# A change to a kernel

A Trainium2 kernel in raw Bass. Each change is traced through the code before it is run; then its result is given, and at the end why.

## The inputs

From the reference program:

~~~python
kernel_name = 'mk_conv_seq_d4_conv_nhwc256_r2_e030a0'
~~~

The reference program's inputs, by name, type and shape:

~~~text
x: float32 [4, 64, 128, 128]
L0_conv_w1: float32 [16, 64]
L0_conv_bn1_gamma: float32 [16]
L0_conv_bn1_beta: float32 [16]
L0_conv_bn1_mean: float32 [16]
L0_conv_bn1_var: float32 [16]
L0_conv_x_min: float32 [16, 4]
L0_conv_x_max: float32 [16, 4]
L0_conv_y_min: float32 [16, 4]
L0_conv_y_max: float32 [16, 4]
L0_conv_bn2_gamma: float32 [64]
L0_conv_bn2_beta: float32 [64]
L0_conv_bn2_mean: float32 [64]
L0_conv_bn2_var: float32 [64]
L1_conv_ln1_w: float32 [4, 64]
L1_conv_ln1_b: float32 [4, 64]
L1_conv_ln2_w: float32 [4, 64]
L1_conv_ln2_b: float32 [4, 64]
L1_conv_w1: float32 [4, 2, 64, 64]
L1_conv_w2: float32 [4, 2, 64, 64]
L1_conv_b1: float32 [4, 2, 64]
L1_conv_b2: float32 [4, 2, 64]
L1_conv_mlp_w1: float32 [4, 64, 256]
L1_conv_mlp_b1: float32 [4, 256]
L1_conv_mlp_w2: float32 [4, 256, 64]
L1_conv_mlp_b2: float32 [4, 64]
L2_conv_w1: float32 [16, 64]
L2_conv_bn1_gamma: float32 [16]
L2_conv_bn1_beta: float32 [16]
L2_conv_bn1_mean: float32 [16]
L2_conv_bn1_var: float32 [16]
L2_conv_x_min: float32 [16, 4]
L2_conv_x_max: float32 [16, 4]
L2_conv_y_min: float32 [16, 4]
L2_conv_y_max: float32 [16, 4]
L2_conv_bn2_gamma: float32 [64]
L2_conv_bn2_beta: float32 [64]
L2_conv_bn2_mean: float32 [64]
L2_conv_bn2_var: float32 [64]
L3_conv_w1: float32 [16, 64]
L3_conv_bn1_gamma: float32 [16]
L3_conv_bn1_beta: float32 [16]
L3_conv_bn1_mean: float32 [16]
L3_conv_bn1_var: float32 [16]
L3_conv_x_min: float32 [16, 4]
L3_conv_x_max: float32 [16, 4]
L3_conv_y_min: float32 [16, 4]
L3_conv_y_max: float32 [16, 4]
L3_conv_bn2_gamma: float32 [64]
L3_conv_bn2_beta: float32 [64]
L3_conv_bn2_mean: float32 [64]
L3_conv_bn2_var: float32 [64]
~~~

## The kernel

This version passes the check below. Parts that the changes do not touch are left out, as marked.

~~~python
from contextlib import ExitStack
import numpy as np
import concourse.bass as bass
from concourse import mybir
F32 = mybir.dt.float32
F16 = mybir.dt.float16
I32 = mybir.dt.int32
ALU = mybir.AluOpType
ACT = mybir.ActivationFunctionType
AX = mybir.AxisListType
P = 128
B, C = 4, 64
# ... lines 13 to 15 left out
L = 4
HID = 256
HC = HID // P
# ... lines 19 to 57 left out
def chain(eng, sem, count, ins):
    count[0] += 1
    ins.then_inc(sem, 1)
    eng.wait_ge(sem, count[0])
# ... lines 62 to 69 left out
def box_layer(nc, layer, const, w, turns, src, dst, zd, s_par, s_z_out):
    tag = f"box{layer}"
    par_before, z_before = layer * 16 * N_PAR, layer * 16 * UNITS // 4
    with ExitStack() as ctx:
# ... lines 74 to 77 left out
        def sem(name):
            return ctx.enter_context(nc.semaphore(f"{tag}_{name}"))
# ... lines 80 to 103 left out
        s_par1, s_var1, s_sqrt1, s_w1, s_bias1 = (sem(x) for x in ("par1", "var1", "sqrt1", "w1", "bias1"))
        s_par_c = sem("par_c")
        s_step, s_sqrt, s_var = (sem(x) for x in ("step", "sqrt", "var"))
        s_unit = [sem(f"unit{i}") for i in range(RING)]
        s_z_mm, s_z_dve, s_z_act = sem("z_mm"), sem("z_dve"), sem("z_act")
        s_z_first = [sem(f"z_first{b}") for b in range(B)]
        s_z_ld, s_x_ld = [sem(f"z_ld{i}") for i in range(3)], [sem(f"x_ld{i}") for i in range(3)]
        s_raw, s_clip, s_taps, s_bn2 = sem("raw"), sem("clip"), sem("taps"), sem("bn2")
        s_f1, s_h1, s_f2, s_pre, s_sum, s_relu = (sem(n) for n in ("f1", "h1", "f2", "pre", "sum", "relu"))
        s_out = [sem(f"out{i}") for i in range(4)]
        def bc(a):
            return a.partition_broadcast(P)
# ... lines 116 to 133 left out
        with nc.Block() as block:
            @block.sync
            def _(sp):
# ... lines 137 to 147 left out
                with nc.allow_non_contiguous_dma("small parameters"):
                    for i, n in enumerate(("bn1_gamma", "bn1_var")):
                        sp.dma_start(bn1r[:, i, :], bc(w[n])).then_inc(s_par1, 16)
                    for h in range(2):
                        sp.dma_start(w1t[h * C:(h + 1) * C, :], w["w1"].rearrange("k c -> c k")).then_inc(s_par1, 16)
# ... lines 153 to 178 left out
            def _(pool):
                par = [(bn2[:, i, :], bc(w[n])) for i, n in enumerate(("bn2_gamma", "bn2_beta", "bn2_mean", "bn2_var"))]
                for ax, names in enumerate((("p_max", "p_min"), ("q_max", "q_min"))):
                    for m, n in enumerate(names):
                        par.append((edges[:, ax, m, :], bc(w[n].rearrange("k n -> (k n)"))))
                par += [(delta[:, 0, :], const[DELTA_Z]), (delta[:, 1, :], const[DELTA]), (ident[:], const[IDENT])]
                assert len(par) == N_PAR
# ... lines 186 to 294 left out
            def _(act):
                with nc.allow_non_contiguous_dma("small parameters"):
                    for i, n in enumerate(("bn1_var", "bn1_gamma", "bn1_mean", "bn1_beta")):
                        act.dma_start(bn1c[:, i:i + 1], w[n].rearrange("(k a) -> k a", a=1).partition_broadcast(P // K)
# ... lines 299 to 400 left out
def box_rows(nc, layer, const, w, src, dst, zd, s_par, s_z_out):
# ... lines 402 to 404 left out
    with ExitStack() as ctx:
# ... lines 406 to 409 left out
        def sem(name):
            return ctx.enter_context(nc.semaphore(f"{tag}_{name}"))
# ... lines 412 to 433 left out
        s_par1, s_var1, s_sqrt1, s_w1, s_bias1 = (sem(n) for n in ("par1", "var1", "sqrt1", "w1", "bias1"))
        s_par_c = sem("par_c")
        s_step, s_sqrt, s_var = (sem(n) for n in ("step", "sqrt", "var"))
        s_image = [sem(f"image{t}") for t in range(UNITS)]
        s_turn, s_rows_dve, s_rows_act = sem("turn"), sem("rows_dve"), sem("rows_act")
        s_z_mm, s_z_dve, s_z_act = sem("z_mm"), sem("z_dve"), sem("z_act")
        s_z_ld = [sem(f"z_ld{i}") for i in range(3)]
        s_raw, s_clip, s_taps, s_bn2 = sem("raw"), sem("clip"), sem("taps"), sem("bn2")
        s_f1, s_h1, s_f2, s_pre, s_sum, s_relu = (sem(n) for n in ("f1", "h1", "f2", "pre", "sum", "relu"))
        s_out = [sem(f"out{i}") for i in range(4)]
        def bc(a):
            return a.partition_broadcast(P)
        with nc.Block() as block:
            @block.sync
            def _(sp):
                with nc.allow_non_contiguous_dma("small parameters"):
                    for i, n in enumerate(("bn1_gamma", "bn1_var")):
                        sp.dma_start(bn1r[:, i, :], bc(w[n])).then_inc(s_par1, 16)
                    for h in range(2):
                        sp.dma_start(w1t[h * C:(h + 1) * C, :], w["w1"].rearrange("k c -> c k")).then_inc(s_par1, 16)
# ... lines 454 to 473 left out
            def _(pool):
                par = [(bn2[:, i, :], bc(w[n])) for i, n in enumerate(("bn2_gamma", "bn2_beta", "bn2_mean", "bn2_var"))]
                for ax, names in enumerate((("p_max", "p_min"), ("q_max", "q_min"))):
                    for m, n in enumerate(names):
                        par.append((edges[:, ax, m, :], bc(w[n].rearrange("k n -> (k n)"))))
                par += [(delta[:, 0, :], const[DELTA_Z1]), (delta[:, 1, :], const[DELTA]), (ident[:], const[IDENT])]
                assert len(par) == N_PAR
# ... lines 481 to 583 left out
            def _(act):
                with nc.allow_non_contiguous_dma("small parameters"):
                    for i, n in enumerate(("bn1_var", "bn1_gamma", "bn1_mean", "bn1_beta")):
                        act.dma_start(bn1c[:, i:i + 1], w[n].rearrange("(k a) -> k a", a=1).partition_broadcast(P // K)
# ... lines 588 to 652 left out
                        pe.wait_ge(s_rows_act, 2 * u + 2)
                        pe.wait_ge(s_rows_dve, 2 * u + 2)
                        if u >= 2:
                            pe.wait_ge((s_z_dve, s_z_act)[u % 2], u // 2)
                        for j in range(4):
                            mm = nc.tensor.matmul(banks[z_banks[u % 2]][j * 2 * K:(j + 1) * 2 * K, :], w1bd[:],
                                                  rows[:, u % 2, j], start=True, stop=True)
                        mm.then_inc(s_z_mm, 1)
                def first(s):
                    k, b = divmod(s, B)
                    if b == 0:
                        pe.wait_ge(s_z_ld[k % 3], 16 * (k // 3 + 1))
                        pe.wait_ge(s_taps, k + 1)
                    if s >= 2:
                        pe.wait_ge(s_h1, s - 1)
                    nc.tensor.matmul(banks[s % 2][:], z[:, k % 3, b, :], taps[:, k % 3, 0].rearrange("p n i -> p (n i)"),
                                     start=True, stop=True).then_inc(s_f1, 1)
                def second(s):
                    k = s // B
                    if s == 1:
                        pe.wait_ge(s_z_dve, UNITS // 2)
                        pe.wait_ge(s_z_act, UNITS // 2)
                    if s >= 3:
                        pe.wait_ge(s_pre, s - 2)
                    pe.wait_ge(s_h1, s + 1)
                    for j in range(NB):
                        mm = nc.tensor.matmul(banks[2 + s % 3][:, j * P:(j + 1) * P], taps[:, k % 3, 1, j, :],
                                              half1[:, s % 2, j, :], start=True, stop=True)
                    mm.then_inc(s_f2, 1)
                first(0)
                for s in range(STEPS):
                    if s + 1 < STEPS:
                        first(s + 1)
                    second(s)
        clear(nc, [s_par1, s_par_c, s_var1, s_sqrt1, s_w1, s_bias1, s_step, s_sqrt, s_var, s_turn, s_rows_dve, s_rows_act,
                   s_z_mm, s_z_dve, s_z_act] + s_image + s_z_ld
                  + [s_raw, s_clip, s_taps, s_bn2, s_f1, s_h1, s_f2, s_pre, s_sum, s_relu] + s_out)
        nc.all_engine_barrier()
GROUPS_K = (K + 2) // 3
GROUP_STEPS = 3 * B
N_PAR = 4 + 4 + 3
N_CHUNK = 17
GROUPS = C // 4
HB = 8
BLOCKS = P // HB
SH = 2 * HB
LOADS = 4
# ... lines 700 to 706 stand in the diff
def image_of(n):
    return n // 8 * 2 + n % 2
def layer_of(n):
    return n // 2 % L
def fresh(n):
    return n < 0 or layer_of(n) == L - 1
def fresh_count(n):
    return sum(fresh(m) for m in range(-2, n) if m + 2 < RUNS)
U_INVERSE, U_FORWARD, U_SPECTRUM, U_BACKWARD, U_NEXT, U_END = 0, 4, 20, 39, 55, 59
REST_SLOTS = (3, 7, 17, 18)
FORWARD_SLOT, SPECTRUM_SLOT, BACKWARD_SLOT = 19, 23, 44
NEXT_SLOTS = (48, 49, 51, 53)
def parts_before(slot):
    if slot <= FORWARD_SLOT:
        return sum(slot > s for s in REST_SLOTS)
    if slot <= SPECTRUM_SLOT:
        return U_FORWARD + 4 * (slot - FORWARD_SLOT)
    if slot <= BACKWARD_SLOT:
        return min(U_SPECTRUM + slot - SPECTRUM_SLOT, U_BACKWARD)
    if slot <= NEXT_SLOTS[0]:
        return U_BACKWARD + 4 * (slot - BACKWARD_SLOT)
    return U_NEXT + sum(slot > s for s in NEXT_SLOTS)
def parts_in(q, s):
    return range(parts_before(4 * q + s), parts_before(4 * q + s + 1))
def chunk(i):
    return 1 if i == 0 else 4
def first_kw(i):
    return HALF if i == 0 else 4 * (i - 1)
def strip_row(k, u):
    return 112 - SH * k if u else SH * k
def block_row(q):
    return strip_row(q // 4, q // 2 % 2) + q % 2 * HB
def strip_pieces(k, u):
    if not u:
        return [(0, SH * k, SH)]
    return [(0, 113 - SH * k, SH)] if k else [(0, 113, SH - 1), (SH - 1, HALF, 1)]
def has_second(number):
    return 0 <= number < SETS * RUNS
def has_first(number):
    return 0 <= number < SETS * RUNS
FIRST_ROOT, END_ROOT = -7, SETS * RUNS - 1
def strips_of(r):
    if (r + 1) % SETS:
        order = ((1, 0, 3), (2, 0, 2), (1, 1, 1), (2, 1, 0))
    else:
        order = ((2, 0, 2), (1, 0, 1), (1, 1, 1), (2, 1, 0))
    return [(kind, u, lag) for kind, u, lag in order if (has_second(r + 1) if kind == 1 else has_first(r + 7))]
def strips_at(n, q):
    r = SETS * n + (q + 2) // 4
    lag = (1 - q) % 4
    return [(r, kind, u) for kind, u, at in strips_of(r) if at == lag] if FIRST_ROOT <= r < END_ROOT else []
def in_mag(r, kind, u):
    return (r + 1) % SETS == 0 and (kind, u) == (1, 1)
def squares_before(r, kind=None, u=None):
    n = sum(len(strips_of(m)) for m in range(FIRST_ROOT, r))
    return n if kind is None else n + [(k, v) for k, v, _ in strips_of(r)].index((kind, u))
# ... lines 763 to 785 left out
    elif j == 10:
        ins = V.scalar_tensor_tensor(out=total, in0=total, scalar=-0.5 * CUBIC ** 3, in1=v, op0=ALU.mult, op1=ALU.mult)
    else:
        ins = V.scalar_tensor_tensor(out=r, in0=total, scalar=1.5 * CUBIC, in1=r, op0=ALU.add, op1=ALU.mult)
    n[0] += 1
    return ins.then_inc(step, 1)
def afno_layers(nc, const, w, src, dst):
    with ExitStack() as ctx:
        def sb(name, shape, dtype=F32):
            return ctx.enter_context(nc.sbuf_tensor(f"a_{name}", shape, dtype))
        def sem(name):
            s = ctx.enter_context(nc.semaphore(f"a_{name}"))
            sems.append(s)
            return s
        def psum(name, cols=BANK):
            return ctx.enter_context(nc.psum_tensor(f"a_{name}", [P, cols], F32))
        sems = []
        wide = psum("wide", 2 * BANK)
        turned, result = psum("turned"), psum("result")
        bank = [psum(f"bank{i}") for i in range(4)]
        x = sb("x", [P, P, C])
        y = [sb(f"y{i}", [P, C, P]) for i in range(2)]
        g = sb("g", [P, KW, 2, C])
        iy = g[:].rearrange("p k r c -> p (k r c)")[:, 0:C * P].rearrange("p (h c) -> p h c", c=C)
        hidden = sb("hidden", [P, 2, HC, 2 * BANK])
        delta = sb("delta", [P, BANK])
        y2, yc = sb("y2", [P, 2, BANK]), sb("yc", [P, 2, BANK])
        sq = sb("sq", [P, SH, C])
        odd = sb("odd", [P, HB, C])
        upper = sb("upper", [P, C, SH])
        stage = sb("stage", [P, 2, SH, C])
        xf = sb("xf", [P, BANK])
        o1 = sb("o1", [P, BANK])
        o2 = sb("o2", [P, 3, 4, 2, C])
        mag = sb("mag", [P, 2, 4, 2, C])
        ends = sb("ends", [P, 2, 2, C])
        stat = sb("stat", [P, 4, SETS, 2, 2 * SH])
        ident, dft_w, dft_h, dft_hi, idft_e, idft_o, sym_e, sym_o = (
            sb(n, [P, P]) for n in ("ident", "dft_w", "dft_h", "dft_hi", "idft_e", "idft_o", "sym_e", "sym_o"))
        mix1_fold, mix2 = sb("mix1_fold", [P, L, P]), sb("mix2", [P, L, P])
        mix1_b, mix1_b0 = sb("mix1_b", [P, L]), sb("mix1_b0", [P, L])
        mix2_b = sb("mix2_b", [P, L, 2 * C])
        up_fold, up_b, up_b2 = sb("up_fold", [P, L, HID]), sb("up_b", [P, L, HC]), sb("up_b2", [P, L, HC])
        down, down_b = sb("down", [P, L, HC, C]), sb("down_b", [P, L])
        ln1, ln2 = sb("ln1", [P, L, 2]), sb("ln2", [P, L, 2])
        room = hidden[:].rearrange("p r j q -> p (r j q)")
        mix1, mix1_s = (room[:, i * L * P:(i + 1) * L * P].rearrange("p (l q) -> p l q", l=L) for i in range(2))
# ... lines 833 to 839 stand in the diff
        s_stage = sem("stage")
        s_step, s_act_step = sem("step"), sem("act_step")
        s_sq, s_sq_read, s_root, s_y, s_fold = (sem(n) for n in ("sq", "sq_read", "root", "y", "fold"))
        s_zero, s_fw, s_g_dve, s_g_act = (sem(n) for n in ("zero", "fw", "g_dve", "g_act"))
        s_fh, s_xf, s_mix1, s_o1, s_mix2, s_o2 = (sem(n) for n in ("fh", "xf", "mix1", "o1", "mix2", "o2"))
        s_mag, s_top, s_masked, s_sym, s_ends = (sem(n) for n in ("mag", "top", "masked", "sym", "ends"))
        s_ih, s_iy = sem("ih"), [sem("iy_dve"), sem("iy_act")]
        s_iw, s_odd, s_even, s_x, s_x_up = (sem(n) for n in ("iw", "odd", "even", "x", "x_up"))
        s_y2, s_tr, s_yc, s_up, s_hid, s_down, s_delta, s_back, s_res = (
            sem(n) for n in ("y2", "tr", "yc", "up", "hid", "down", "delta", "back", "res"))
        def four(a):
            return a.rearrange("p (a b) -> p a b", a=4)
        def rows(a):
            return a.rearrange("p (h c) -> p h c", c=C)
        def squares_of(r, kind, u):
            return mag[:].rearrange("p t k r c -> p (t k r) c") if in_mag(r, kind, u) else sq[:]
        def spilled(k, u, n):
            return 16 * (n + 1) * len(strip_pieces(k, u))
        def staged(k, u, n):
            i = fresh_count(n)
            return 16 * (SETS * i + k + 1 + (i + 1 if u else 0))
        def strip_of(n, k, u):
            row = strip_row(k, u)
            return stage[:, u] if fresh(n) else x[:, row:row + SH]
        def copy_spectrum(i, copy, negate, eng, step, count):
            ps, cs = four(bank[i % 4]), slice(4 * i, 4 * i + 4)
            re, im = ps[:, :, 0:KW].rearrange("p c k -> p k c"), ps[:, :, KW:P].rearrange("p c k -> p k c")
            copy(g[HALF:P, 1:KW - 1, 0, cs], im[HALF:P])
            chain(eng, step, count, negate(g[HALF:P, :, 1, cs], re[HALF:P]))
            copy(g[0:HALF + 1, :, 0, cs], re[0:HALF + 1])
            return copy(g[0:HALF + 1, 1:KW - 1, 1, cs], im[0:HALF + 1])
        def periods():
            for n in range(-2, RUNS + 1):
                for q in range(BLOCKS if n < RUNS else 2):
                    yield n, q
        def parts(n, q, s, inverse, forward, spectrum, backward):
            for u in parts_in(q, s):
                if u < U_FORWARD:
                    if 0 <= n < RUNS:
                        inverse(n, INVERSES // 2 + u)
                elif 0 <= n + 1 < RUNS:
                    if u < U_SPECTRUM:
                        forward(n + 1, u - U_FORWARD)
                    elif u < U_BACKWARD:
                        spectrum(n + 1, u - U_SPECTRUM)
                    elif u < U_NEXT:
                        backward(n + 1, u - U_BACKWARD)
                    else:
                        inverse(n + 1, u - U_NEXT)
        with nc.Block() as block:
# ... lines 890 to 976 left out
                    G.tensor_tensor(to, strip_of(n, k, u).rearrange("p h c -> p c h"), std.broadcast_to([P, C, SH]),
                                    ALU.mult).then_inc(s_y, 1)
                def fold(n, k, half):
                    number, m = SETS * (n + 2) + k, SH if k else SH - 1
                    yn, here = y[n % 2], slice(113 - SH * k, 113 - SH * k + m)
                    mirrored = slice(P - here.start, P - here.stop, -1)
                    if half == 0:
                        pool.wait_ge(s_y, 2 * number + 2)
                        if k == 0:
                            G.tensor_copy(yn[:, :, HALF:HALF + 1], upper[:, :, SH - 1:SH])
                        G.tensor_tensor(yn[:, :, here], yn[:, :, mirrored], upper[:, :, 0:m], ALU.subtract)
                    else:
                        G.tensor_tensor(yn[:, :, mirrored], yn[:, :, mirrored], upper[:, :, 0:m], ALU.add
                                        ).then_inc(s_fold, 1)
                def spectrum(n, t):
                    for j in ((t - 3,) if t < N_CHUNK + 1 else (t - 3, t - 2)):
                        if 0 <= j < N_CHUNK:
                            masked(n, j)
                def masked(n, j):
                    before, mask = N_CHUNK * n, mag[:, j % 2, :, 0]
                    kw, lo = first_kw(j), 1 if j < 2 else 0
                    pool.wait_ge(s_top, 2 * (before + j + 1))
                    if j < 2:
                        ins = G.tensor_tensor(ends[:, 1 - j], o2[:, j % 3, 0], mask[:, 0:1].broadcast_to([P, 2, C]), ALU.mult)
                    if j > 0:
                        for r in range(2):
                            to = slice(r * HALF + kw + lo, r * HALF + kw + 4)
                            ins = G.tensor_tensor(y[n % 2][:, :, to].rearrange("p c k -> p k c"), o2[:, j % 3, lo:4, r],
                                                  mask[:, lo:4], ALU.mult)
                    ins.then_inc(s_masked, 1)
                for n, q in periods():
                    Q = BLOCKS * n + q
                    m, k = (n, q // 4 - 1) if q >= 4 else (n - 1, SETS - 1)
                    comes = -2 <= m and m + 2 < RUNS
                    for s in range(4):
                        parts(n, q, s, inverse, other, spectrum, other)
                        if s == 0 and 0 <= Q + 2 < BLOCKS * RUNS:
                            normalise(Q + 2)
                        late = 1 if q == 10 else 0
                        if s - late in (0, 2) and comes:
                            if q % 4 == 2:
                                next_y(m, k, s // 2)
                            if q % 4 == 3:
                                fold(m, k, s // 2)
            @block.vector
            def _(dve):
# ... lines 1023 to 1029 stand in the diff
                    V.tensor_scalar(mix1_s[:, l], mix1[:, l], ln1[:, l, 0:1], None, ALU.mult)
                    V.tensor_scalar(up_s[:, l], up[:, l], ln2[:, l, 0:1], None, ALU.mult).then_inc(s_wscaled, 1)
                for l in range(L):
                    dve.wait_ge(s_wfold, l + 1)
                    V.tensor_copy(mix1_fold[:, l], bank[l][:, 0:P])
                    V.tensor_copy(up_fold[:, l], bank[l][:, P:P + HID])
                    V.scalar_tensor_tensor(out=mix1_b0[:, l:l + 1], in0=bank[l][:, P + HID:P + HID + 1], scalar=float(P),
                                           in1=mix1_b[:, l:l + 1], op0=ALU.mult, op1=ALU.add)
                    V.tensor_tensor(up_b2[:, l], bank[l][:, P + HID + 1:P + HID + 1 + HC], up_b[:, l], ALU.add
                                    ).then_inc(s_wready, 1)
                def inverse(n, j):
                    ev, od = rows(bank[2 * (j % 2)]), rows(bank[2 * (j % 2) + 1])
                    here, lo, m = slice(HB * j, HB * j + HB), 120 - HB * j, HB if j else HB - 1
                    if j % 2 == 0:
                        for u in range(2):
                            dve.wait_ge(s_reload[j + u], spilled(j // 2, u, n))
                    dve.wait_ge(s_iw, INVERSES * n + j + 1)
                    V.tensor_tensor(x[:, here], ev, x[:, here], ALU.add)
                    V.tensor_tensor(x[:, lo:lo + m], ev[:, ::-1][:, 0:m], x[:, lo:lo + m], ALU.add).then_inc(s_even, 1)
                    dve.wait_ge(s_even, INVERSES * n + j + 1)
                    dve.wait_ge(s_odd, INVERSES * n + j + 1)
                    row = slice(HB * j + HB - m, HB * j + HB)
                    V.tensor_tensor(x[:, row], od[:, 0:m][:, ::-1], x[:, row], ALU.add).then_inc(s_x, 1)
                def forward(n, i):
                    if i % 2 == 0:
                        if i == 0:
                            if n:
                                dve.wait_ge(s_iw, INVERSES * n)
                            V.memset(g[0:HALF, 0:KW:KW - 1, 1, :], 0.0)
                            V.memset(g[HALF:P, 0:KW:KW - 1, 0, :], 0.0).then_inc(s_zero, 1)
                            dve.wait_ge(s_zero, 2 * n + 1)
                        dve.wait_ge(s_fw, GROUPS * n + i + 1)
                        copy_spectrum(i, V.tensor_copy, lambda o, a: V.tensor_scalar(o, a, -1.0, None, ALU.mult),
                                      dve, s_step, count).then_inc(s_g_dve, 1)
                def spectrum(n, t):
                    m1, before = y[n % 2], N_CHUNK * n
                    if t == 0:
                        dve.wait_ge(s_g_dve, GROUPS // 2 * (n + 1))
                        dve.wait_ge(s_g_act, GROUPS // 2 * (n + 1))
                        V.memset(g[HALF:HALF + 1, 0:KW:KW - 1, 1, :], 0.0).then_inc(s_zero, 1)
                    j = t - 2
                    if 0 <= j < N_CHUNK:
                        k = chunk(j)
                        dve.wait_ge(s_mix2, before + j + 1)
                        if j >= 3:
                            dve.wait_ge(s_masked, before + j - 2)
                        V.tensor_tensor(o2[:, j % 3, 0:k].rearrange("p k r c -> p k (r c)"), four(bank[3])[:, 0:k],
                                        mix2_b[:, layer_of(n), None, :].broadcast_to([P, k, P]), ALU.add
# ... lines 1078 to 1090 left out
                    dve.wait_ge(s_top, 2 * (before + j) + 1)
                    V.tensor_scalar(top[:, 0:k], top[:, 0:k], THR, None, ALU.is_gt).then_inc(s_top, 1)
                def backward(n, i):
                    if i % 2 == 0:
                        dve.wait_ge(s_ih, GROUPS * n + i + 1)
                        V.tensor_copy(iy[:, :, 4 * i:4 * i + 4], four(bank[i % 4]).rearrange("p c h -> p h c")
                                      ).then_inc(s_iy[0], 1)
                def residual(i):
                    row = block_row(i % BLOCKS)
                    dve.wait_ge(s_back, i + 1)
                    V.tensor_tensor(x[:, row:row + HB], rows(result), x[:, row:row + HB], ALU.add).then_inc(s_res, 1)
                def sum_up(r, kind, u):
                    if kind == 1:
                        n, k = divmod(r + 1, SETS)
                        dve.wait_ge((s_x, s_x_up)[u], INVERSES * n + 2 * k + 2)
                        row = strip_row(k, u)
                        strip = x[:, row:row + SH]
                    else:
                        n, k = divmod(r + 7, SETS)
                        n -= 2
                        if fresh(n):
                            dve.wait_ge(s_stage, 2 * (SETS * fresh_count(n) + k) + u + 1)
                        else:
                            dve.wait_ge(s_res, BLOCKS * n + 4 * k + 2 * u + 2)
                        strip = strip_of(n, k, u)
                    i = squares_before(r, kind, u)
                    V.tensor_reduce(stat[:, 0, r % SETS, kind - 1, u * SH:(u + 1) * SH], strip, AX.X, ALU.add)
                    dve.wait_ge(s_sq, i + 1)
                    V.tensor_reduce(stat[:, 1, r % SETS, kind - 1, u * SH:(u + 1) * SH], squares_of(r, kind, u), AX.X, ALU.add
                                    ).then_inc(s_sq_read, 1)
                def root(r, js):
                    lo, hi = 0 if has_second(r + 1) else 1, 2 if has_first(r + 7) else 1
                    if js[0] == 0:
                        dve.wait_ge(s_sq_read, squares_before(r + 1))
                        if has_second(r - 3):
                            dve.wait_ge(s_y2, 4 * (r - 3) + 4)
                        if has_first(r + 3):
                            dve.wait_ge(s_y, 2 * (r + 3) + 2)
                    for j in js:
                        root_step(nc, dve, s_step, count, lambda p: stat[:, p, r % SETS, lo:hi, :], j)
                        if j == ROOT_STEPS - 1:
                            dve.wait_ge(s_step, count[0])
                            dve.sem_inc(s_root, 1)
                for n, q in periods():
                    Q, r = BLOCKS * n + q, SETS * n + q // 4
                    parts(n, q, 0, inverse, forward, spectrum, backward)
                    if 0 <= Q - 2 < BLOCKS * RUNS:
# ... lines 1138 to 1152 stand in the diff
                A = nc.scalar.activation
# ... lines 1154 to 1180 stand in the diff
                    A(odd[:].rearrange("p h c -> p (h c)"), bank[2 * (j % 2) + 1][:], ACT.Copy).then_inc(s_odd, 1)
                def forward(n, i):
                    if i % 2 == 1:
                        if i == 1:
                            act.wait_ge(s_zero, 2 * n + 1)
                        act.wait_ge(s_fw, GROUPS * n + i + 1)
                        copy_spectrum(i, lambda o, a: A(o, a, ACT.Copy), lambda o, a: A(o, a, ACT.Copy, scale=-1.0),
                                      act, s_act_step, count).then_inc(s_g_act, 1)
                def spectrum(n, t):
                    before, l = N_CHUNK * n, layer_of(n)
                    j = t - 1
                    if 0 <= j < N_CHUNK:
                        cols = chunk(j) * P
                        if j == 0:
                            act.wait_ge(s_wready, l + 1)
                        act.wait_ge(s_mix1, before + j + 1)
                        if j >= 1:
                            act.wait_ge(s_mix2, before + j)
                        first = 0
                        if j == 1:
                            A(o1[:, 0:1], bank[2][:, 0:1], ACT.Relu, bias=mix1_b0[:, l:l + 1])
                            first = 1
                        A(o1[:, first:cols], bank[2][:, first:cols], ACT.Relu, bias=mix1_b[:, l:l + 1]
                          ).then_inc(s_o1, 1)
                    if t < N_CHUNK:
                        cols = chunk(t) * P
                        act.wait_ge(s_fh, before + t + 1)
                        if t >= 1:
                            act.wait_ge(s_mix1, before + t)
                        A(xf[:, 0:cols], bank[0][:, 0:cols], ACT.Copy).then_inc(s_xf, 1)
                def magnitude(n, t):
                    before, j = N_CHUNK * n, t - 2
                    if 0 <= j < N_CHUNK:
                        k = chunk(j)
                        act.wait_ge(s_o2, before + j + 1)
                        if j == 0 and n:
                            act.wait_ge(s_sq_read, squares_before(SETS * (n - 1) - 1, 1, 1) + 1)
                        if j >= 2:
                            act.wait_ge(s_masked, before + j - 1)
                        A(mag[:, j % 2, 0:k], o2[:, j % 3, 0:k], ACT.Abs).then_inc(s_mag, 1)
                def other(n, i):
                    pass
                def backward(n, i):
                    if i % 2 == 1:
                        act.wait_ge(s_ih, GROUPS * n + i + 1)
                        A(iy[:, :, 4 * i:4 * i + 4], four(bank[i % 4]).rearrange("p c h -> p h c"), ACT.Copy
                          ).then_inc(s_iy[1], 1)
                def gelu(i, j):
                    l = layer_of(i // BLOCKS)
                    act.wait_ge(s_up, HC * i + j + 1)
                    if j == 0 and i >= 2:
                        act.wait_ge(s_down, i - 1)
                    A(hidden[:, i % 2, j], wide[:], ACT.Gelu, bias=up_b2[:, l, j:j + 1]).then_inc(s_hid, 1)
                def operand(i):
                    act.wait_ge(s_tr, i + 1)
                    if i >= 2:
                        act.wait_ge(s_up, HC * (i - 1))
                    A(yc[:, i % 2], turned[:], ACT.Copy).then_inc(s_yc, 1)
                def mlp_delta(i):
                    l = layer_of(i // BLOCKS)
                    act.wait_ge(s_down, i + 1)
                    if i >= 1:
                        act.wait_ge(s_back, i)
                    A(delta[:], result[:], ACT.Identity, bias=down_b[:, l:l + 1]).then_inc(s_delta, 1)
                def square(r, kind, u):
                    if kind == 1:
                        n, k = divmod(r + 1, SETS)
                        act.wait_ge((s_x, s_x_up)[u], INVERSES * n + 2 * k + 2)
                        row = strip_row(k, u)
                        strip = x[:, row:row + SH]
                    else:
                        n, k = divmod(r + 7, SETS)
                        n -= 2
                        if fresh(n):
                            act.wait_ge(s_stage, 2 * (SETS * fresh_count(n) + k) + u + 1)
                        else:
                            act.wait_ge(s_res, BLOCKS * n + 4 * k + 2 * u + 2)
                        strip = strip_of(n, k, u)
                    i = squares_before(r, kind, u)
                    if in_mag(r, kind, u):
                        act.wait_ge(s_masked, N_CHUNK * (n + 1))
                    elif i:
                        act.wait_ge(s_sq_read, i)
                    A(squares_of(r, kind, u), strip, ACT.Square).then_inc(s_sq, 1)
                def fill_stage(n, k, u):
                    number = SETS * (n + 2) + k
                    if k == 0:
                        act.wait_ge(s_raw[n % 2], 16 * LOADS * (fresh_count(n) // 2 + 1))
                    if number:
                        act.wait_ge(s_y, 2 * number - 2 + u + 1)
                    if fresh_count(n) or k:
                        act.wait_ge(s_stage_out[u], staged(k - 1, u, n) if k else 16 * (SETS + u) * fresh_count(n))
                    for a, h, m in strip_pieces(k, u):
                        ins = A(stage[:, u, a:a + m], y[n % 2][:, :, h:h + m].rearrange("p c h -> p h c"), ACT.Copy)
                    ins.then_inc(s_stage, 1)
                for n, q in periods():
                    Q = BLOCKS * n + q
                    mlp = 0 <= Q < BLOCKS * RUNS
                    if mlp:
                        gelu(Q, 0)
                    if q % 4 == 3 and n + 2 < RUNS and fresh(n):
                        fill_stage(n, q // 4, 0)
                    parts(n, q, 0, inverse, forward, spectrum, backward)
                    if 0 <= Q + 1 < BLOCKS * RUNS:
                        operand(Q + 1)
                    parts(n, q, 0, other, other, magnitude, other)
                    if q != 12:
                        for strip in strips_at(n, q):
                            square(*strip)
                    parts(n, q, 1, inverse, forward, spectrum, backward)
                    if q == BACKWARD_SLOT // 4 - 1:
# ... lines 1292 to 1297 stand in the diff
                    if 0 <= Q - 1 < BLOCKS * RUNS:
                        mlp_delta(Q - 1)
                    parts(n, q, 2, other, other, magnitude, other)
# ... lines 1301 to 1307 stand in the diff
                        if -2 <= m and m + 2 < RUNS and fresh(m):
                            fill_stage(m, k, 1)
            @block.tensor
            def _(pe):
                M = nc.tensor.matmul
                pe.wait_ge(s_const, 16 * 9)
                for l in range(L):
                    pe.wait_ge(s_wscaled, 2 * l + 2)
                    M(bank[l][:, 0:P], centre, mix1_s[:, l], start=True, stop=True)
                    M(bank[l][:, P:P + HID], centre, up_s[:, l], start=True, stop=True)
                    M(bank[l][:, P + HID:P + HID + 1], mix1[0:C, l], ln1[0:C, l, 1:2], start=True, stop=True)
                    for j in range(HC):
                        mm = M(bank[l][:, P + HID + 1 + j:P + HID + 2 + j], up[0:C, l, j * P:(j + 1) * P], ln2[0:C, l, 1:2],
                               start=True, stop=True)
                    mm.then_inc(s_wfold, 1)
                def inverse(n, j):
                    if j == 0:
                        pe.wait_ge(s_iy[0], GROUPS // 2 * (n + 1))
                        pe.wait_ge(s_iy[1], GROUPS // 2 * (n + 1))
                    elif j >= 2:
                        pe.wait_ge(s_x, INVERSES * n + j - 1)
                    ev, od = bank[2 * (j % 2)], bank[2 * (j % 2) + 1]
                    low = P - HB - HB * j + 1
                    M(ev[:], idft_e[:], iy[:, HB * j:HB * j + HB], start=True, stop=True)
                    if j == 0:
                        M(od[:, (HB - 1) * C:], idft_e[:], iy[:, HALF:HALF + 1], start=True, stop=True)
                    high = min(low + HB, P)
                    M(od[:, 0:(high - low) * C], idft_o[:], iy[:, low:high], start=True, stop=True).then_inc(s_iw, 1)
                def forward(n, i):
                    if i == 0:
                        pe.wait_ge(s_fold, SETS * (n + 1))
                        if n:
                            pe.wait_ge(s_x, INVERSES * n - 1)
                        else:
                            pe.wait_ge(s_wready, L)
                    if i == 2 and n:
                        pe.wait_ge(s_x, INVERSES * n)
                    if i >= 4:
                        pe.wait_ge((s_g_dve, s_g_act)[i % 2], GROUPS // 2 * n + i // 2 - 1)
                    for c in range(4):
                        mm = M(bank[i % 4][:, c * P:(c + 1) * P], y[n % 2][:, 4 * i + c, :], dft_w[:], start=True, stop=True)
                    mm.then_inc(s_fw, 1)
                def spectrum(n, t):
                    before, l = N_CHUNK * n, layer_of(n)
                    j = t - 2
                    if 0 <= j < N_CHUNK:
                        pe.wait_ge(s_o1, before + j + 1)
                        if j >= 1:
                            pe.wait_ge(s_o2, before + j)
                        for k in range(chunk(j)):
                            mm = M(bank[3][:, k * P:(k + 1) * P], o1[:, k * P:(k + 1) * P], mix2[:, l],
# ... lines 1359 to 1391 left out
                def mlp_up(i, j):
                    l = layer_of(i // BLOCKS)
                    pe.wait_ge(s_yc, i + 1)
                    if i or j:
                        pe.wait_ge(s_hid, HC * i + j)
# ... lines 1397 to 1401 left out
                def mlp_down(i):
                    l = layer_of(i // BLOCKS)
                    pe.wait_ge(s_hid, HC * (i + 1))
                    if i:
                        pe.wait_ge(s_res, i)
                    for j in range(HC):
                        for half in range(2):
                            mm = M(result[half * C:(half + 1) * C, :], down[:, l, j, :],
                                   hidden[:, i % 2, j, half * BANK:(half + 1) * BANK], start=j == 0, stop=j == HC - 1)
# ... lines 1411 to 1442 left out
LAYER_INPUTS = {
    "L0_conv": ["w1", "bn1_gamma", "bn1_beta", "bn1_mean", "bn1_var", "x_min", "x_max", "y_min", "y_max",
                "bn2_gamma", "bn2_beta", "bn2_mean", "bn2_var"],
    "L1_conv": ["ln1_w", "ln1_b", "ln2_w", "ln2_b", "w1", "w2", "b1", "b2", "mlp_w1", "mlp_b1", "mlp_w2", "mlp_b2"],
}
LAYER_INPUTS["L2_conv"] = LAYER_INPUTS["L3_conv"] = LAYER_INPUTS["L0_conv"]
def build(nc, ins, out):
    const = ins["constants"]
    part = {t: {n: ins[f"{t}_{n}"] for n in names} for t, names in LAYER_INPUTS.items()}
    def scratch(name, shape):
        return nc.dram_tensor(name, shape, F32, kind="Internal").ap()
# ... lines 1454 to 1471 left out
def kernel(**inputs):
# ... lines 1473 to 1478 left out
    aps = {n: nc.dram_tensor(f"in_{n}", a.shape, mybir.dt.from_np(a.dtype), kind="ExternalInput").ap()
           for n, a in arrays.items()}
    out = nc.dram_tensor("out", (B, C, P, P), F32, kind="ExternalOutput").ap()
# ... lines 1482 to 1484 left out
~~~

## The check

Each version is built for the chip and then run in the instruction-level simulator with its race detector on. The run must end, and the outputs must be finite and agree with the reference within bounds. A version can fail by a data race, a semaphore race, a deadlock, NaN or inf, wrong values, a read of memory that it has not written, or a refusal by the build. The simulator fills memory that was never written with NaN and refuses most reads of bytes that still belong to an earlier tile. The race detector takes semaphore waits and drains, with what follows from them, as order. Queue order serves between TensorE's matmuls and transposes, except in the row-tile case below; on another engine it does not order a compute instruction's write after an earlier compute instruction's read, whatever the distance. It also counts as data races, when nothing orders them, two engines on one PSUM bank and 32-partition quadrant, reads included; two matmuls from different row tiles of one tiling mode into one bank and quadrant; and two Pool instructions in which different Q7 cores both read or both write the same 16 partitions, the cores being counted from each operand's start partition. A wait on an engine's compute instruction covers its earlier compute instructions. Most reads of SBUF or PSUM bytes last written under another tensor's name are refused, padding included.

## Change 1, to the kernel above

~~~diff
--- before.py
+++ after.py
@@ -700,7 +700,7 @@
 INVERSES = HALF // HB
 SETS = 4
 RUNS = B * L
-N_WLOAD = 22
+N_WLOAD = 25
 RSQRT_GUESS = 0x5F3759DF
 CUBIC = 3.0 / 8.0
 ROOT_STEPS = 12
@@ -833,7 +833,7 @@
         up, up_s = (room[:, (2 + 2 * i) * L * P:(4 + 2 * i) * L * P].rearrange("p (l q) -> p l q", l=L) for i in range(2))
         centre = room[:, 6 * L * P:6 * L * P + P]
         s_const, s_wscaled, s_wfold, s_wready = (sem(n) for n in ("const", "wscaled", "wfold", "wready"))
-        s_w = [sem(f"w{i}") for i in range(L)]
+        s_w = sem("w")
         s_raw = [sem(f"raw{i}") for i in range(2)]
         s_spill, s_reload = [sem(f"spill{i}") for i in range(8)], [sem(f"reload{i}") for i in range(8)]
         s_stage_out = [sem(f"stage_out{i}") for i in range(2)]
@@ -1023,7 +1023,8 @@
                 count = [0]
                 V = nc.vector
                 for l in range(L):
-                    dve.wait_ge(s_w[l], 16 * N_WLOAD)
+                    if l == 0:
+                        dve.wait_ge(s_w, 16 * N_WLOAD)
                     V.tensor_scalar(mix2[C:P, l, 0:C], mix2[C:P, l, 0:C], -1.0, None, ALU.mult)
                     V.tensor_scalar(mix1[C:P, l, 0:C], mix1[C:P, l, 0:C], -1.0, None, ALU.mult).then_inc(s_wscaled, 1)
                     dve.wait_ge(s_wscaled, 2 * l + 1)
@@ -1138,15 +1139,15 @@
                         residual(Q - 2)
                     for s in range(1, 4):
                         parts(n, q, s, inverse, forward, spectrum, backward)
-                        if s == (3 if q in (5, 12) else 1):
-                            for strip in strips_at(n, q):
+                        if s == (3 if q == 5 else 1):
+                            for strip in (strips_at(n, 12)[1:] if q == 13 else []) + strips_at(n, q)[:1]:
                                 sum_up(*strip)
                         if FIRST_ROOT <= r < END_ROOT:
-                            if q in (1, 13) and s == 1:
+                            if q == 1 and s == 1:
                                 root(r, range(ROOT_STEPS))
-                            if (q, s) in ((5, 3), (9, 2)):
+                            if (q, s) in ((5, 3), (9, 2), (13, 2)):
                                 root(r, range(ROOT_STEPS // 2))
-                            if (q, s) in ((6, 1), (9, 3)):
+                            if (q, s) in ((6, 1), (9, 3), (14, 1)):
                                 root(r, range(ROOT_STEPS // 2, ROOT_STEPS))
             @block.scalar
             def _(act):
@@ -1154,27 +1155,30 @@
                 count = [0]
                 with nc.allow_non_contiguous_dma("small weights"):
                     act.dma_start(centre, const[CENTRE]).then_inc(s_const, 16)
-                    for l in range(L):
-                        loads = []
-                        for t, n in ((mix1, "w1"), (mix2, "w2")):
-                            for i in range(2):
-                                for j in range(2):
-                                    loads.append((t[i * C:(i + 1) * C, l, j * C:(j + 1) * C], w[n][l, (i + j) % 2]))
-                        for t, n in ((ln1, "ln1"), (ln2, "ln2")):
-                            for i in range(2):
-                                loads.append((t[i * C:(i + 1) * C, l, 0:1], w[n + "_w"][l].rearrange("(c a) -> c a", a=1)))
-                            loads.append((t[0:C, l, 1:2], w[n + "_b"][l].rearrange("(c a) -> c a", a=1)))
-                        loads.append((mix1_b[:, l:l + 1], w["b1"][l].rearrange("r (c a) -> (r c) a", a=1)))
-                        loads.append((mix2_b[:, l], w["b2"][l].rearrange("r c -> (r c)").partition_broadcast(P)))
+                    loads = []
+                    for t, n in ((mix1, "w1"), (mix2, "w2")):
                         for i in range(2):
-                            loads.append((up[i * C:(i + 1) * C, l], w["mlp_w1"][l]))
-                        loads.append((up_b[:, l], w["mlp_b1"][l].rearrange("(j p) -> p j", p=P)))
-                        loads.append((down[:, l], w["mlp_w2"][l].rearrange("(j p) c -> p j c", p=P)))
+                            for j in range(2):
+                                loads.append((t[i * C:(i + 1) * C, :, j * C:(j + 1) * C],
+                                              w[n][:, (i + j) % 2].rearrange("l c d -> c l d")))
+                    for t, n in ((ln1, "ln1"), (ln2, "ln2")):
                         for i in range(2):
-                            loads.append((down_b[i * C:(i + 1) * C, l:l + 1], w["mlp_b2"][l].rearrange("(c a) -> c a", a=1)))
-                        assert len(loads) == N_WLOAD
-                        for o, i in loads:
-                            act.dma_start(o, i).then_inc(s_w[l], 16)
+                            loads.append((t[i * C:(i + 1) * C, :, 0], w[n + "_w"].rearrange("l c -> c l")))
+                        loads.append((t[0:C, :, 1], w[n + "_b"].rearrange("l c -> c l")))
+                    for i in range(2):
+                        loads.append((mix1_b[i * C:(i + 1) * C, :], w["b1"][:, i].rearrange("l c -> c l")))
+                    for i in range(2):
+                        loads.append((up[i * C:(i + 1) * C], w["mlp_w1"].rearrange("l c q -> c l q")))
+                    for j in range(HC):
+                        loads.append((up_b[:, :, j], w["mlp_b1"][:, j * P:(j + 1) * P].rearrange("l p -> p l")))
+                        loads.append((down[:, :, j], w["mlp_w2"][:, j * P:(j + 1) * P].rearrange("l p c -> p l c")))
+                    for i in range(2):
+                        loads.append((down_b[i * C:(i + 1) * C, :], w["mlp_b2"].rearrange("l c -> c l")))
+                    loads.append((mix2_b[:].rearrange("p l q -> p (l q)"),
+                                  w["b2"].rearrange("l r c -> (l r c)").partition_broadcast(P)))
+                    assert len(loads) == N_WLOAD
+                    for o, i in loads:
+                        act.dma_start(o, i).then_inc(s_w, 16)
                 def inverse(n, j):
                     act.wait_ge(s_iw, INVERSES * n + j + 1)
                     act.wait_ge(s_x_up, INVERSES * n + j)
@@ -1292,6 +1296,9 @@
                         parts(n, q, 1, other, other, magnitude, other)
                     if mlp:
                         gelu(Q, 1)
+                    if q == 12:
+                        for strip in strips_at(n, q)[:1]:
+                            square(*strip)
                     if q != BACKWARD_SLOT // 4 - 1:
                         parts(n, q, 1, other, other, magnitude, other)
                     parts(n, q, 2, inverse, forward, spectrum, backward)
@@ -1301,7 +1308,7 @@
                     parts(n, q, 3, inverse, forward, spectrum, backward)
                     parts(n, q, 3, other, other, magnitude, other)
                     if q == 12:
-                        for strip in strips_at(n, q):
+                        for strip in strips_at(n, q)[1:]:
                             square(*strip)
                     if q % 4 == 0:
                         m, k = (n, q // 4 - 1) if q else (n - 1, SETS - 1)
~~~

### Trace

1. The hunks, in order.
 - `N_WLOAD` goes from 22 to 25.
 - `s_w` changes from a list of L semaphores to one semaphore.
 - The Vector weight loop waits once, at `l == 0`, on `s_w`.
 - The Vector main loop: the two strips of q=12 are no longer both summed at s=3. The first is summed at q=12 s=1, the rest at q=13 s=1. The root of q=13 moves from s=1 to halves at (13,2) and (14,1). This touches `stat`, `sq`, `mag`, `s_sq`, `s_sq_read`, `s_root`.
 - The Activation weight loads are merged over l: `mix1`, `mix2`, `ln1`, `ln2`, `mix1_b`, `up`, `up_b`, `down`, `down_b`, `mix2_b`.
 - The Activation main loop: at q=12 `square` of the first strip moves up to just after `gelu(Q, 1)`; the remaining strip stays at the end of s=3.

2. Load count. The mix1/mix2 loops give 2·2·2 = 8. The ln loops give 3 each, so 14. `mix1_b` gives 2 (16), `up` 2 (18), the HC loop 2·2 = 4 (22), `down_b` 2 (24), `mix2_b` 1 (25). `assert len(loads) == N_WLOAD` holds.

3. Load shapes. `t[i*C:(i+1)*C, :, j*C:(j+1)*C]` is [64,4,64] and `w[n][:, (i + j) % 2]` rearranged to "c l d" is [64,4,64]. `ln1[.., :, 0]` is [64,4] against "c l". `up[i*C:(i+1)*C]` is [64,4,256] against "c l q". `up_b[:, :, j]` is [128,4] against "p l", and `down[:, :, j]` is [128,4,64] against "p l c". `mix2_b` flattens to 512 columns, matching L·2·C = 512. Every SBUF side takes its partitions from dim 0, as the Trainium skill's SBUF page demands. The largest element-wise load has 128·4 = 512 runs, well below the DMA page's limit of 65,535 descriptors per engine. The strided ones are inside `allow_non_contiguous_dma`.

4. Does one semaphore for 25 loads in flight let a wait pass early? The DMA page warns that intermediate values prove nothing about one transfer. The only printed wait is `dve.wait_ge(s_w, 16 * N_WLOAD)` = 400, the whole total, so it passes only when all 25 have landed. Later readers, such as the TensorE weight folds, wait on `s_wscaled`, which Vector increments after that wait. The loads close on this line.

5. Which strips sit at q=12 and q=13? At q=12, r = 4n + 14//4 = 4n+3 and lag = (1−12)%4 = 1. Since (r+1)%4 = 0 the order is (2,0,2), (1,0,1), (1,1,1), (2,1,0), so lag 1 gives (1,0) and (1,1). At q=13, r is again 4n+3 and lag is 0, giving (2,1). For n=−1, r=−1: `has_second(0)` and `has_first(6)` are both true, so all three exist. For n=−2, r=−5: `has_second(-4)` is false, so q=12 has no strips and the moves of its strips first act at n=−1. At other q the lags are distinct, so `[:1]` drops nothing.

6. Square numbers at r=−1. For m from −7 to −2 only kind 2 exists, two strips each: 12. So (2,0) is 12, (1,0) is 13, (1,1) is 14 and (2,1) is 15.

7. Where the inverse parts fall near there. `parts_before(48)` = 39+4·4 = 55; slot 49 gives 56, slots 50 and 51 give 57, slots 52 and 53 give 58, slot 54 gives 59. Hence inverse(0, 0) is at q12 s0, inverse(0, 1) at q12 s1, inverse(0, 2) at q12 s3, and inverse(0, 3) at q13 s1 (u=58).

8. Is (1,0) at q=12 too early? Vector sums it after `parts(n, 12, 1)`, by which time inverse j=0,1 are issued and `s_x` reaches 8·0+2. Activation's `square` waits `s_x >= 2` after its own `parts(n, q, 1)` has issued the `s_odd` increment for j=1. The wait `s_sq_read >= 13` needs (2,0), summed at q=11 s=1. Vector then waits `s_sq >= 14`, which that square gives. This pair makes progress, and rows 0:16 are complete.

9. (1,1) at the end of q=12 on Activation: `in_mag` is true, so it waits `s_masked >= 17` and `s_x_up >= 2`, writes `mag`, and raises `s_sq` to 15. It does not wait `s_sq_read`. Its write is separate from `sq`, so the delayed sum has a live buffer.

10. Now q=13. Does Activation's (2,1) square still find its predecessor summed? The code before `parts(n, 13, 1)` on Activation is
 `if q != 12: for strip in strips_at(n, q): square(*strip)`.
 For (2,1), `in_mag` is false and i=15, so `act.wait_ge(s_sq_read, 15)` is issued. Number 14, strip (1,1), must therefore be summed by Vector first.

11. Vector's sum of (1,1) is now at q=13 s=1, and it follows `parts(n, q, s, inverse, forward, spectrum, backward)` of the same s. By step 7 that call runs `inverse(0, 3)`, which contains `dve.wait_ge(s_odd, INVERSES * n + j + 1)` = 4. The only printed increment of `s_odd` is the Activation copy into `odd` inside its own `inverse`. Its fourth is issued by `parts(n, 13, 1, ...)`, which stands after the (2,1) square of step 10.

12. Is there another way round? Could `s_sq_read` reach 15 otherwise? Its printed increments are one per `sum_up`, on Vector in order: 12 from kind 2, then (2,0) is the 13th and (1,0) the 14th, so it stands at 14. Could the fourth `s_odd` come from an earlier slot? Step 7 gives Activation inverses 0 to 2 by the end of q12, so `s_odd` stands at 3. Activation waits for 15 while Vector, which would supply it, waits for 4 from Activation. The cycle is closed and no other engine's printed code enters it.

13. Comparison with the earlier order: both q=12 strips were summed at q=12 s=3, after inverse(0, 2) only, which needs `s_odd >= 3`. Activation issues that before its q=13 square, so the older version had no such cycle. Moving (1,1) past inverse(0, 3) creates it.

14. Remaining place: the root of r=−1 at (13,2) and (14,1) needs `s_sq_read >= squares_before(0)` = 16. It comes after (2,1)'s sum in Vector order, so its position is consistent, but it is never reached.

15. Weighing. The loads and the q=12 move close on the full 400 count and on `s_x`, `s_sq`. The cycle of steps 10 to 12 is certain on every schedule, at n=−1, q=13, before any output is stored by later runs. No data race or unwritten read was found ahead of it. The forecast is that Activation and Vector stop on `s_sq_read` and `s_odd`, a deadlock.

Verdict before the run: it deadlocks (chance of passing: 3 in 100).

### Result

The version deadlocked.

~~~text
DeadlockException: Deadlock detected!
simulate(): machine quiescent with 27 timeline(s) still parked — deadlock:
  core 0 I-12980: parked on SemWait { wait: SyncWait { sync_type: semaphore, id: 178, ant_name: Some("a_sq_read"), wait_mode: sem_ge_imm, wait_value: Some(15), wait_reg: None }, receive_overhead_ns: 8 }
  core 0 I-20634: parked on SemWait { wait: SyncWait { sync_type: semaphore, id: 205, ant_name: Some("a_y2"), wait_mode: sem_ge_imm, wait_value: Some(1), wait_reg: None }, receive_overhead_ns: 29 }
  core 0 I-2138: parked on SemWait { wait: SyncWait { sync_type: semaphore, id: 174, ant_name: Some("a_stage"), wait_mode: sem_ge_imm, wait_value: Some(15), wait_reg: None }, receive_overhead_ns: 0 }
  core 0 I-2961: parked on SemWait { wait: SyncWait { sync_type: semaphore, id: 201, ant_name: Some("a_odd"), wait_mode: sem_ge_imm, wait_value: Some(4), wait_reg: None }, receive_overhead_ns: 8 }
[cut]
~~~

## Trying a fix

Steps 10 to 12 found it. Activation's (2,1) square is the wait on `a_sq_read` for 15; Vector, inside `inverse(0, 3)`, waits on `a_odd` for 4 too, but the printed `a_odd` line, I-2961, is GpSimd's wait for the same count. The list is cut. Strip (1,1) must be summed before that inverse, so its sum goes to the end of q=12.

~~~diff
--- before.py
+++ after.py
@@ -1141,5 +1141,8 @@
                         parts(n, q, s, inverse, forward, spectrum, backward)
                         if s == (3 if q == 5 else 1):
-                            for strip in (strips_at(n, 12)[1:] if q == 13 else []) + strips_at(n, q)[:1]:
+                            for strip in strips_at(n, q)[:1]:
+                                sum_up(*strip)
+                        if (q, s) == (12, 3):
+                            for strip in strips_at(n, q)[1:]:
                                 sum_up(*strip)
                         if FIRST_ROOT <= r < END_ROOT:
~~~

Vector now waits `s_sq >= 15` after inverse(0, 2), and Activation gives it at the end of q=12 before asking `s_sq_read >= 15`. That is the passing kernel's place for this sum. The early (1,0) pair, the split root at (13,2) and (14,1), and the merged loads remain. The split root has the pattern of q=5 and q=6. The left-out TensorE order around `gelu(Q, 1)` is the main risk. Chance of passing: 88 in 100.

The patched version passed the check.

The run confirms that the (1,1) sum at q=12, s=3 ends the deadlock and leaves no fault behind it in the simulator; the patched version was not run on a chip. It cures the fault but gives up the sum's deferral to q=13. "Strip (1,1) must be summed before that inverse" is too strong: that sum reads `mag`, so the wait in `square` could instead ask for `i - 1` for a (2,1) strip that follows a (1,1) strip held in `mag`; after a (1,1) strip held in `sq` it still needs `i`.

## Why change 1 failed

In-order engines stop for good when each waits for an increment that the other issues later; the rule comes from the semaphore waits in the two streams, so a chip would hang too (not run). Before the change, Vector's (1,1) sum stood ahead of `inverse(0, 3)`. The wait `act.wait_ge(s_sq_read, i)` counts that sum although it reads `mag`; reusing `sq` needs only the sum of (1,0).

The trace in hindsight. Step 12 decided it, joining the waits of steps 10 and 11, and step 13 named the place that the patched version restores. Step 4's merged `s_w` wait, the early (1,0) square of step 8 and the split root of step 14 stay in the patched version, which passes with them together; none was run alone. Step 12's remark on other engines rested on printed code only; the message shows waits on `a_y2` and `a_stage` parked as well, neither of them one of the cycle's two semaphores.

To carry over. When a consumer's step is moved past another wait on its engine, check whether that wait's producer first waits for the moved step, and whether the producer's reuse wait counts a step that never used its buffer.
